# Bank hand-over waits at the head of the final tile loop in a fused two-layer LoRA kernel

A Trainium2 kernel in raw Bass, reviewed for correctness before it was run.

## The reference

~~~python
import numpy as np
import jax
import jax.numpy as jnp
def _softmax(x, axis=-1):
    return jax.nn.softmax(x, axis=axis)
def _gelu(x):
    return jax.nn.gelu(x, approximate=True)
def _silu(x):
    return jax.nn.silu(x)
def _sigmoid(x):
    return jax.nn.sigmoid(x)
def _layernorm(x, axis=-1, eps=1e-05):
    m = jnp.mean(x, axis=axis, keepdims=True)
    v = jnp.var(x, axis=axis, keepdims=True)
    return (x - m) / jnp.sqrt(v + eps)
def _scatter_add(tgt, idx, src, axis=0):
    return tgt.at[idx].add(src)
def _segment_sum(src, seg, n):
    return jax.ops.segment_sum(src, seg, n)
kernel_name = 'mk_cond_resid_d2_seqx_r4_ffe75e'
def setup_inputs(seed: int=0):
    np.random.seed(seed)
    _w = jnp.asarray
    def _rec_inputs():
        import jax
        import jax.numpy as jnp
        _rk = jax.random.key(seed)
        x = -0.000125 + 0.9999 * jax.random.normal(jax.random.fold_in(_rk, 1), (8, 256, 1024), jnp.float32)
        _lenS = 256 - jax.random.randint(jax.random.fold_in(_rk, 7), (8,), 0, max(1, 256 // 4) + 1, jnp.int32)
        _lenS2 = 256 - jax.random.randint(jax.random.fold_in(_rk, 8), (8,), 0, max(1, 256 // 4) + 1, jnp.int32)
        itok_B_0_2 = jax.random.randint(jax.random.fold_in(_rk, 11), (8,), 0, 3, jnp.int32)
        itok_B_0_23 = jax.random.randint(jax.random.fold_in(_rk, 12), (8,), 0, 24, jnp.int32)
        return (x, itok_B_0_2, itok_B_0_23)
    x, itok_B_0_2, itok_B_0_23 = _rec_inputs()
    def _L0_cond_setup():
        import jax, jax.numpy as jnp
        import numpy as np
        B, S, D_IN, D_OUT = (4, 512, 1024, 1024)
        R, NUM_LABELERS = (32, 5)
        LORA_SCALING = 16 / 32
        key = jax.random.key(seed)
        k1, k2, k3, k4, k5 = jax.random.split(key, 5)
        x = jax.random.normal(k1, (B, S, D_IN), dtype=jnp.float32)
        labeler_index = jax.random.randint(k2, (B,), 0, NUM_LABELERS, dtype=jnp.int64)
        W = jax.random.normal(k3, (D_OUT, D_IN), dtype=jnp.float32) * 0.02
        lora_A = jax.random.normal(k4, (NUM_LABELERS, D_IN, R), dtype=jnp.float32) * 0.02
        lora_B_w = jax.random.normal(k5, (D_OUT, R), dtype=jnp.float32) * 0.02
        return {'x': x, 'labeler_index': labeler_index, 'W': W, 'lora_A': lora_A, 'lora_B_w': lora_B_w}
    _L0_cond_all = _L0_cond_setup()
    _L0_cond_in = {k: v for k, v in _L0_cond_all.items() if k in ('W', 'lora_A', 'lora_B_w')}
    del _L0_cond_all
    def _L1_cond_setup():
        import jax, jax.numpy as jnp
        import numpy as np
        R = 16
        ALPHA = 32
        SCALING = ALPHA / R
        SLOTS = 32
        IN_F = 1024
        OUT_F = 1024
        B, T = (8, 256)
        key = jax.random.key(seed)
        k1, k2, k3, k4, k5, k6 = jax.random.split(key, 6)
        x = jax.random.normal(k1, (B, T, IN_F), dtype=jnp.float32)
        adapter_mapping = jax.random.randint(k2, (B,), 0, SLOTS, dtype=jnp.int32)
        W = jax.random.normal(k3, (OUT_F, IN_F), dtype=jnp.float32) * 0.02
        b = jax.random.normal(k4, (OUT_F,), dtype=jnp.float32) * 0.02
        lora_As = jax.random.normal(k5, (SLOTS, IN_F, R), dtype=jnp.float32) * 0.02
        lora_Bs = jax.random.normal(k6, (SLOTS, R, OUT_F), dtype=jnp.float32) * 0.02
        return {'x': x, 'adapter_mapping': adapter_mapping, 'W': W, 'b': b, 'lora_As': lora_As, 'lora_Bs': lora_Bs}
    _L1_cond_all = _L1_cond_setup()
    _L1_cond_in = {k: v for k, v in _L1_cond_all.items() if k in ('W', 'b', 'lora_As', 'lora_Bs')}
    del _L1_cond_all
    return {'x': x, 'itok_B_0_2': itok_B_0_2, 'itok_B_0_23': itok_B_0_23, 'L0_cond_W': _L0_cond_in['W'], 'L0_cond_lora_A': _L0_cond_in['lora_A'], 'L0_cond_lora_B_w': _L0_cond_in['lora_B_w'], 'L1_cond_W': _L1_cond_in['W'], 'L1_cond_b': _L1_cond_in['b'], 'L1_cond_lora_As': _L1_cond_in['lora_As'], 'L1_cond_lora_Bs': _L1_cond_in['lora_Bs']}
def reference(x, itok_B_0_2, itok_B_0_23, L0_cond_W, L0_cond_lora_A, L0_cond_lora_B_w, L1_cond_W, L1_cond_b, L1_cond_lora_As, L1_cond_lora_Bs):
    import jax
    import jax.numpy as jnp
    def _L0_cond_ref(x, labeler_index, W, lora_A, lora_B_w):
        import jax, jax.numpy as jnp
        import numpy as np
        B, S, D_IN, D_OUT = (4, 512, 1024, 1024)
        R, NUM_LABELERS = (32, 5)
        LORA_SCALING = 16 / 32
        base = jnp.einsum('bsi,oi->bso', x, W)
        labelers_A = lora_A[labeler_index]
        low = jnp.einsum('bsi,bir->bsr', x, labelers_A)
        delta = jnp.einsum('bsr,or->bso', low, lora_B_w) * LORA_SCALING
        return base + delta
    def _L1_cond_ref(x, adapter_mapping, W, b, lora_As, lora_Bs):
        import jax, jax.numpy as jnp
        import numpy as np
        R = 16
        ALPHA = 32
        SCALING = ALPHA / R
        SLOTS = 32
        IN_F = 1024
        OUT_F = 1024
        B, T = (8, 256)
        base_out = jnp.einsum('bti,oi->bto', x, W) + b
        A = lora_As[adapter_mapping]
        Bm = lora_Bs[adapter_mapping]
        lora_h = jnp.einsum('bti,bir->btr', x, A)
        lora_out = jnp.einsum('btr,bro->bto', lora_h, Bm)
        return base_out + lora_out * SCALING
    x = x + _L0_cond_ref(x, itok_B_0_2, L0_cond_W, L0_cond_lora_A, L0_cond_lora_B_w)
    x = x + _L1_cond_ref(x, itok_B_0_23, L1_cond_W, L1_cond_b, L1_cond_lora_As, L1_cond_lora_Bs)
    return x
_drawn_inputs = setup_inputs
def setup_inputs(seed=0):
    import zlib
    import numpy as np
    out = dict(_drawn_inputs(seed))
    spreads = {}
    factors = {'L1_cond_b': 5.047}
    for name, (base, spread) in spreads.items():
        noise = np.random.default_rng([zlib.crc32(name.encode()), seed]).standard_normal(out[name].shape)
        drawn = base * np.exp(spread * noise) if base else spread * noise
        out[name] = jnp.asarray(drawn.astype(out[name].dtype))
    for name, factor in factors.items():
        out[name] = (out[name] * factor).astype(out[name].dtype)
    return out
~~~

## The kernel before

This version failed with a data race:

~~~text
PsumBankConflict: PSUM bank conflict (core 0): PE WRITE(bank3) and the earlier DVE READ(bank3) both use PSUM bank 3, partitions 0-31, and nothing orders them: the earlier instruction is DVE instruction #75 and engine PE is only synchronized with DVE instructions through #72. Two engines may not access one 2048-byte PSUM bank within the same 32-partition quadrant at the same time, reads included and whether or not their bytes overlap (here partitions 0-127 on DVE and 0-127 on PE): the bank is one single-ported RAM per partition and the hardware does not arbitrate. On trn2 the NEFF runs to completion and NRT reports TRAINIUM_NC_ERROR_TYPE_PSUM_COLLISION (NRT_EXEC_COMPLETED_WITH_ERR, code 1004), a colliding read can return corrupted data and a colliding Activation or DVE write is mostly dropped; measured for every pairing of a PE write, an Activation read or write and a DVE read or write in one block, clean across quadrants and across banks. Order the two with a semaphore wait, or put them on different banks. (neuron-cc's scheduler fences such pairs, in a pass concourse does not run; Tile serializes the accesses to each PSUM bank.)
Prior Instruction I-1098 : DVE TensorTensor wait:S[s_act]>=58 out=[dt.float32r@MB_52_set+4912:[[9728, 128], [1, 512]]] in=[dt.float32@bank3_set:[[512, 128], [1, 512]], dt.float32@MB_52_set+48:[[9728, 128], [1, 512]]] op=AluOpType.subtract  update:S[s_dve]++1
[cut]
~~~

~~~python
from contextlib import ExitStack
import concourse.bass as bass
from concourse import mybir
ACT = mybir.ActivationFunctionType
ALU = mybir.AluOpType
BF16 = mybir.dt.bfloat16
F32 = mybir.dt.float32
F32R = mybir.dt.float32r
I32 = mybir.dt.int32
B, T, D, RA, RB, NL, NS = 8, 256, 1024, 32, 16, 5, 32
S0, S1 = 0.5, 2.0
K = D // 128
NT = B * 2
U = RA + RB
CH = 280
MBW = 512 + 2 * U
RW = 2 * D + U
NWARM = 8
class Order:
    def __init__(self, names):
        self.names = list(names)
        self.at = {n: i + 1 for i, n in enumerate(self.names)}
        assert len(self.at) == len(self.names)
def split_pieces(m):
    return [(0, 256), (256, 512), (512, 1024)] if m == 0 else [(0, 1024)]
def early_loads():
    out = []
    for m in range(K):
        out.append(("C0", m, 0))
        for p in range(len(split_pieces(m))):
            out.append(("A", m, p))
        if m == 2:
            out.append(("B0", 0, 0))
        if m == 4:
            out.append(("A1", 0, 0))
        if m >= 4:
            out.append(("C1", 2 * (m - 4), 0))
            out.append(("C1", 2 * (m - 4) + 1, 0))
    out.append(("B1", 0, 0))
    return out
def lora_kernel(nc, xT, w0, w1T, la, lb, las, lbs, bias, i0, i1, out):
    LOADS = early_loads()
    pe_names = (
        [("P1", i) for i in range(K)] + [("GT", c) for c in range(3)] + [("BP", c) for c in range(2)]
        + [("TR", j) for j in range(2)] + [("TB", g, c) for g in range(2) for c in range(2)]
        + [("P2s", m) for m in range(K - 1)] + [("P2", i) for i in range(K)]
    )
    for t in range(NT):
        pe_names += [("U", t), ("UT", t), ("Z1", t), ("Z2", t)]
    pe_at = Order(pe_names).at
    act_prog, dve_prog = [], []
    for kind, m, p in LOADS:
        if kind == "A":
            lo, hi = split_pieces(m)[p]
            if lo <= 128 * m < hi:
                dve_prog.append(("I", kind, m))
        if (kind == "C0" and m < 4) or (kind == "C1" and m >= 4):
            dve_prog.append(("I", kind, m))
        act_prog.append(("H", kind, m, p))
        if kind == "B0":
            act_prog.append(("ZB",))
        dve_prog.append(("L", kind, m, p))
        if kind == "B0":
            dve_prog.append(("LB",))
    for i in range(K):
        act_prog.append(("MH", 0, i))
        dve_prog.append(("ML", 0, i))
    dve_prog += [("TM",)]
    act_prog += [("TMH",), ("GTS", 0), ("GTS", 1)]
    dve_prog += [("TML",), ("GTS", 2)]
    for c in range(2):
        act_prog.append(("BT", c))
        dve_prog.append(("BR", c))
    act_prog += [("BQ", 1), ("BQ", 2), ("BQ", 3)]
    for j in range(2):
        act_prog.append(("GH", j))
        dve_prog.append(("GL", j))
    for g in range(2):
        for c in range(2):
            dve_prog.append(("RG", g, c))
    for g in range(2):
        act_prog.append(("RH", g))
        dve_prog.append(("RL", g))
    act_prog.append(("bH",))
    dve_prog.append(("bL",))
    for h in range(2):
        act_prog.append(("xH", 0, h))
        dve_prog.append(("xL", 0, h))
    def slots(b):
        act_prog.extend([("aH", b), ("gH", b)])
        dve_prog.extend([("aL", b), ("gL", b)])
    slots(0)
    slots(1)
    for i in range(K):
        act_prog.append(("MH", 1, i))
        dve_prog.append(("ML", 1, i))
    for t in range(NT):
        b, h = divmod(t, 2)
        act_prog += [("UH", t), ("ST", t)]
        dve_prog += [("UL", t)]
        if b + 1 < B:
            act_prog.append(("xH", b + 1, h))
            dve_prog.append(("xL", b + 1, h))
            if h == 0 and b >= 1:
                slots(b + 1)
        dve_prog += [("zU", t), ("zO", t)]
        act_prog += [("zF", t)]
        if t == NT - 1:
            dve_prog.append(("zG", t))
    act_at, dve_at = Order(act_prog).at, Order(dve_prog).at
    P2BANK = [3, 4, 1, 2, 5, 6, 7, 0]
    SETS = [(3, 4, 1), (2, 5, 6)]
    TBANK = [7, 0]
    ctx = ExitStack()
    with ctx:
        sem = lambda n: ctx.enter_context(nc.semaphore(n))
        base = -(-nc.sbuf_base // 64) * 64
        arena = ctx.enter_context(nc.sbuf_tensor("arena", [128, (nc.sbuf_usable_end - base) // 4 - 16], F32))
        used = [0]
        def at(name, shape, dt, offset):
            return nc.alloc_sbuf_tensor_at(name, [128] + shape, dt, offset=base + offset)
        def region(size):
            o = used[0]
            used[0] += size
            return o
        ABLK, CBLK = 2144 * 4, 4096
        oA = region(K * ABLK)
        oC1 = region(K * CBLK)
        oCM = region(2 * K * MBW * 4)
        oMA = region(2 * K * 512 * 4)
        oRG = region(16384)
        oB1 = region(8192)
        oGHL = region(8192)
        oS = region(3072)
        oID = region(512)
        oMK = region(64)
        oUS = region(1024)
        assert base + used[0] <= nc.sbuf_usable_end
        A = at("A", [K, 2144], F32R, oA)
        C1 = at("C1", [K, 2, 512], F32R, oC1)
        C0 = at("C0", [K, 2, 512], F32R, oCM)
        MB = at("MB", [2, K, MBW], F32R, oCM)
        gts = at("gts", [D], F32, oCM + 32768)
        ZB = at("ZB", [K, 64], F32R, oCM + 32768 + 4096)
        Rg = at("Rg", [2, D], F32, oCM)
        Brep = at("Brep", [D], F32, oCM + 8192)
        Bt = at("Bt", [D], F32, oCM + 12288)
        braw = at("braw", [D], F32, oCM + 16384)
        bHL = at("bHL", [2, D], F32R, oCM + 20480)
        MA = at("MA", [2, K, 512], F32R, oMA)
        rawA = [at(f"rawA{i}", [D], F32, oMA + 4096 * i) for i in range(4)]
        rawC = [at(f"rawC{i}", [512], F32, oMA + 16384 + 2048 * i) for i in range(4)]
        rawB0 = at("rawB0", [K, RA], F32, oMA + 24576)
        rawA1 = at("rawA1", [B, K, RB], F32, oMA + 25600)
        RG = at("RG", [2, 2, D], F32R, oRG)
        A1 = at("A1", [2, K, B * RB], F32R, oRG)
        rawB1 = at("rawB1", [D], F32, oRG + 8192)
        B1 = at("B1", [2, D], F32R, oB1)
        G = at("G", [2, K, B * RB], F32R, oGHL)
        warm = at("warm", [512], BF16, oGHL)
        Tm = at("Tm", [B, RA], F32, oS)
        THL = at("THL", [2, B, RA], F32R, oS + 1024)
        rawA0 = [at(f"rawA0{i}", [K, RA], F32, oS + 1024 * i) for i in range(2)]
        ST = [at(f"ST{i}", [128], F32R, oS + 2048 + 512 * i) for i in range(2)]
        ident = at("ident", [128], F32, oID)
        mask = at("mask", [B], F32, oMK)
        US = [at(f"US{i}", [128], F32R, oUS + 512 * i) for i in range(2)]
        XHL = [at(f"XHL{i}", [2, K, T], F32R, oA + ABLK * 3 * i) for i in range(2)]
        xraw = [at(f"xraw{i}", [K, T], F32, oA + ABLK * (3 * i + 2)) for i in range(2)]
        zo = [at(f"zo{i}", [D], F32, oA + ABLK * 6 + 4096 * i) for i in range(4)]
        R = [at(f"R{i}", [RW], F32R, oC1 + CBLK * 3 * i) for i in range(2)]
        bank = [ctx.enter_context(nc.psum_tensor(f"bank{i}", [128, 512], F32)) for i in range(8)]
        s_pe, s_act, s_dve = sem("s_pe"), sem("s_act"), sem("s_dve")
        s_pool = sem("s_pool")
        d_A = [sem(f"d_A{i}") for i in range(4)]
        d_A0p = [sem(f"d_A0p{i}") for i in range(3)]
        d_C = [sem(f"d_C{i}") for i in range(4)]
        d_B0, d_A1, d_B1, d_bias = sem("d_lb"), sem("d_las"), sem("d_lbs"), sem("d_bias")
        d_x = [sem(f"d_x{i}") for i in range(2)]
        d_a0 = [sem(f"d_a0{i}") for i in range(2)]
        d_R = [sem(f"d_R{i}") for i in range(2)]
        d_z = [sem(f"d_z{i}") for i in range(4)]
        pool_at = Order(["warm", "id0", "ident", "mk0", "mk1", "mask", "zb", "us0", "us1", "R0", "R1"]).at
        c_index = {}
        for kind, m, _ in LOADS:
            if kind in ("C0", "C1"):
                c_index[kind, m] = len(c_index)
        c_order = sorted(c_index, key=c_index.get)
        def last_a(m):
            return len(split_pieces(m)) - 1
        R_DMAS = {b: (80 if b < 2 else 64) for b in range(B)}
        def r_ready(b):
            return sum(R_DMAS[c] for c in range(b % 2, b + 1, 2))
        block = ctx.enter_context(nc.Block())
        @block.gpsimd
        def _(eng):
            eng.memset(warm[:, :], 0.0).then_inc(s_pool, 1)
            eng.memset(ident[:, :], 0.0).then_inc(s_pool, 1)
            eng.wait_ge(s_pool, pool_at["id0"])
            eng.affine_select(out=ident[:, :], in_=ident[:, :], compare_op=ALU.not_equal, fill=1.0, base=0,
                              pattern=[[-1, 128]], channel_multiplier=1).then_inc(s_pool, 1)
            eng.memset(mask[:, :], S0).then_inc(s_pool, 1)
            eng.wait_ge(s_pool, pool_at["mk0"])
            eng.affine_select(out=mask[:, :], in_=mask[:, :], compare_op=ALU.is_ge, fill=0.0, base=0,
                              pattern=[[-RB, B]], channel_multiplier=1).then_inc(s_pool, 1)
            eng.wait_ge(s_pool, pool_at["mk1"])
            eng.affine_select(out=mask[:, :], in_=mask[:, :], compare_op=ALU.is_ge, fill=0.0, base=RB - 1,
                              pattern=[[RB, B]], channel_multiplier=-1).then_inc(s_pool, 1)
            eng.memset(ZB[:, :, 0:RA].bitcast(F32), 0.0).then_inc(s_pool, 1)
            for i in range(2):
                eng.memset(US[i][:, 0:U].bitcast(F32), 0.0)
                eng.memset(US[i][:, U:U + 1].bitcast(F32), 1.0)
                eng.memset(US[i][:, U + 1:128].bitcast(F32), 0.0).then_inc(s_pool, 1)
            for i in range(2):
                eng.wait_ge(s_pe, pe_at["P2s", 3 * i + 2])
                eng.memset(R[i][:, :].bitcast(F32), 0.0).then_inc(s_pool, 1)
        @block.sync
        def _(eng):
            def load(kind, m, p):
                if kind == "A":
                    lo, hi = split_pieces(m)[p]
                    if m >= 4:
                        eng.wait_ge(s_dve, dve_at["L", "A", m - 4, last_a(m - 4)])
                    s = d_A0p[p] if m == 0 else d_A[m % 4]
                    eng.dma_start(rawA[m % 4][:, lo:hi], w0[128 * m:128 * (m + 1), lo:hi]).then_inc(s, 16)
                elif kind in ("C0", "C1"):
                    n = c_index[kind, m]
                    if n >= 4:
                        k0, m0 = c_order[n - 4]
                        eng.wait_ge(s_dve, dve_at["L", k0, m0, 0])
                    o = 512 * (kind == "C1")
                    eng.dma_start(rawC[n % 4][:, :], w1T[128 * m:128 * (m + 1), o:o + 512]).then_inc(d_C[n % 4], 16)
                elif kind == "B0":
                    eng.dma_start(rawB0[:, :, :], lb).then_inc(d_B0, 16)
                elif kind == "A1":
                    for b in range(B):
                        eng.dma_start(rawA1[:, b, :, :], las[bass.ds(ia1[b], 1), :, :, :].rearrange(
                            "o p k r -> p (o k) r")).then_inc(d_A1, 16)
                elif kind == "B1":
                    for b in range(B):
                        eng.dma_start(rawB1[RB * b:RB * (b + 1), :], lbs[bass.ds(ia1[b], 1), :, :].rearrange(
                            "o r n -> (o r) n")).then_inc(d_B1, 16)
            ia0, ia1 = [], []
            for n, (kind, m, p) in enumerate(LOADS):
                if kind == "A1":
                    for b in range(B):
                        ia1.append(eng.value_load(i1[0:1, b:b + 1], min_val=0, max_val=NS - 1))
                load(kind, m, p)
            for b in range(B):
                ia0.append(eng.value_load(i0[0:1, b:b + 1], min_val=0, max_val=NL - 1))
            def load_a0(b):
                if b >= 2:
                    eng.wait_ge(s_dve, dve_at["aL", b - 2])
                eng.dma_start(rawA0[b % 2][:, :, :], la[bass.ds(ia0[b], 1), :, :, :].rearrange(
                    "o p k r -> p (o k) r")).then_inc(d_a0[b % 2], 16)
            def load_x(b):
                if b >= 2:
                    eng.wait_ge(s_dve, dve_at["xL", b - 2, 1])
                eng.dma_start(xraw[b % 2][:, :, :], xT[b]).then_inc(d_x[b % 2], 16)
            def load_r(b):
                g, q = divmod(b, 4)
                s = d_R[b % 2]
                def move(o, i):
                    eng.dma_start(o.bitcast(F32), i.bitcast(F32)).then_inc(s, 16)
                if b < 2:
                    eng.wait_ge(s_pool, pool_at[f"R{b}"])
                    move(R[b % 2][48:49, 0:2 * D], bHL[0:1, :, :].rearrange("p a n -> p (a n)"))
                else:
                    eng.wait_ge(s_pe, pe_at["Z2", 2 * (b - 2) + 1])
                u = RG[32 * q:32 * q + 32, g, :, :]
                v = B1[RB * b:RB * (b + 1), :, :]
                move(R[b % 2][0:32, 0:2 * D], u.rearrange("p a n -> p (a n)"))
                move(R[b % 2][64:96, 0:D], u[:, 0, :])
                move(R[b % 2][32:48, 0:2 * D], v.rearrange("p a n -> p (a n)"))
                move(R[b % 2][96:112, 0:D], v[:, 0, :])
            def store(t):
                if t < NT - 1:
                    eng.wait_ge(s_act, act_at["zF", t])
                    eng.wait_ge(s_dve, dve_at["zO", t])
                    eng.dma_start(out[128 * t:128 * (t + 1), :], zo[t % 4][:, :]).then_inc(d_z[t % 4], 16)
                else:
                    eng.wait_ge(s_dve, dve_at["zO", t])
                    eng.dma_start(out[128 * t:128 * (t + 1), 512:D], zo[t % 4][:, 512:D]).then_inc(d_z[t % 4], 16)
                    eng.wait_ge(s_act, act_at["zF", t])
                    eng.wait_ge(s_dve, dve_at["zG", t])
                    eng.dma_start(out[128 * t:128 * (t + 1), 0:512], zo[t % 4][:, 0:512]).then_inc(d_z[t % 4], 16)
            eng.wait_ge(s_pe, pe_at["BP", 1])
            eng.dma_start(braw[0:1, :], bias).then_inc(d_bias, 16)
            eng.wait_ge(s_pe, pe_at["TB", 1, 1])
            load_a0(0)
            load_a0(1)
            eng.wait_ge(s_pe, pe_at["P2s", 2])
            load_x(0)
            eng.wait_ge(s_act, act_at["bH",])
            eng.wait_ge(s_dve, dve_at["bL",])
            load_r(0)
            eng.wait_ge(s_pe, pe_at["P2s", 5])
            load_x(1)
            load_r(1)
            for t in range(NT):
                b, h = divmod(t, 2)
                if t >= 1:
                    store(t - 1)
                if h == 0 and b >= 1 and b + 1 < B:
                    load_r(b + 1)
                if h == 0 and b + 2 < B:
                    load_a0(b + 2)
                    load_x(b + 2)
            store(NT - 1)
            for i in range(4):
                eng.wait_ge(d_z[i], 16 * (NT // 4 + (i == (NT - 1) % 4)))
        def parts(kind, m, p):
            if kind == "A":
                lo, hi = split_pieces(m)[p]
                s, v = (d_A0p[p], 16) if m == 0 else (d_A[m % 4], 16 * (m // 4 + (m % 4 != 0)))
                return rawA[m % 4][:, lo:hi], A[:, m, lo:hi], A[:, m, 1088 + lo:1088 + hi], s, v
            if kind in ("C0", "C1"):
                n = c_index[kind, m]
                c = C0 if kind == "C0" else C1
                return rawC[n % 4][:, :], c[:, m, 0, :], c[:, m, 1, :], d_C[n % 4], 16 * (n // 4 + 1)
            if kind == "B0":
                return rawB0[:, :, :], A[:, :, D:D + RA], A[:, :, D + RA:D + 2 * RA], d_B0, 16
            if kind == "A1":
                h, l = (A1[:, x, :, :].rearrange("p k (b r) -> p b k r", b=B) for x in range(2))
                return rawA1[:, :, :, :], h, l, d_A1, 16 * B
            return rawB1[:, :], B1[:, 0, :], B1[:, 1, :], d_B1, 16 * B
        def slot(b, x):
            o = 0 if b % 2 == 0 else U + 512
            return MB[:, x, :, o:o + RA], MB[:, x, :, o + RA:o + U]
        def u_cols(t):
            o = 0 if (t // 2) % 2 == 0 else CH - U
            return slice(o, o + U)
        def z_cols(t):
            if (t // 2) % 2 == 0:
                return slice(U, CH), slice(512, 744), slice(744, D)
            return slice(0, CH - U), slice(792, D), slice(512, 792)
        @block.scalar
        def _(eng):
            def copy(o, i, scale=1.0):
                return eng.activation(o, i, ACT.Copy, scale=scale)
            for op in act_prog:
                k = op[0]
                if k == "H":
                    _, kind, m, p = op
                    raw, h, _, s, v = parts(kind, m, p)
                    eng.wait_ge(s, v)
                    if ("I", kind, m) in dve_at:
                        lo, hi = split_pieces(m)[p] if kind == "A" else (0, 512)
                        if kind != "A" or lo <= 128 * m < hi:
                            eng.wait_ge(s_dve, dve_at["I", kind, m])
                    ins = copy(h, raw, S1 if kind == "B1" else 1.0)
                elif k == "ZB":
                    eng.wait_ge(s_pool, pool_at["zb"])
                    ins = copy(ZB[:, :, RA:2 * RA], rawB0[:, :, :])
                elif k == "MH":
                    _, c, i = op
                    if c == 0:
                        eng.wait_ge(s_pe, pe_at["P1", i])
                        if i == 0:
                            eng.wait_ge(s_dve, dve_at["L", *LOADS[-1]])
                        ins = copy(MA[:, 0, i, :], bank[i][:, :])
                    else:
                        eng.wait_ge(s_pe, pe_at["P2", i])
                        ins = copy(MB[:, 0, i, U:U + 512], bank[P2BANK[i]][:, :])
                elif k == "TMH":
                    eng.wait_ge(s_dve, dve_at["TM",])
                    ins = copy(THL[:, 0, :, :], Tm[:, :, :])
                elif k == "GTS":
                    c = op[1]
                    eng.wait_ge(s_pe, pe_at["GT", c])
                    ins = copy(gts[:, 352 * c:352 * (c + 1)], bank[c][:, 0:352])
                elif k == "BT":
                    c = op[1]
                    eng.wait_ge(s_pe, pe_at["BP", 1])
                    ins = copy(Bt[0:32, 512 * c:512 * (c + 1)], bank[3 + c][32:64, :], S0)
                elif k == "BQ":
                    q = op[1]
                    eng.wait_ge(s_dve, dve_at["BR", 1])
                    ins = copy(Brep[32 * q:32 * q + 32, :], Brep[0:32, :])
                elif k == "GH":
                    j = op[1]
                    eng.wait_ge(s_pe, pe_at["TR", j])
                    ins = copy(G[:, 0, 4 * j:4 * j + 4, :].rearrange("p k n -> p (k n)"), bank[1 + j][:, :])
                elif k == "RH":
                    g = op[1]
                    eng.wait_ge(s_dve, dve_at["RG", g, 1])
                    ins = copy(RG[:, g, 0, :], Rg[:, g, :])
                elif k == "bH":
                    eng.wait_ge(d_bias, 16)
                    ins = copy(bHL[0:1, 0, :], braw[0:1, :])
                elif k == "xH":
                    _, b, h = op
                    if h == 0:
                        eng.wait_ge(d_x[b % 2], 16 * (b // 2 + 1))
                    if b >= 2:
                        eng.wait_ge(s_pe, pe_at["Z2", 2 * (b - 2) + h])
                    elif b == 1:
                        eng.wait_ge(s_pe, pe_at["P2s", 4])
                    ins = copy(XHL[b % 2][:, 0, :, 128 * h:128 * (h + 1)], xraw[b % 2][:, :, 128 * h:128 * (h + 1)])
                elif k == "aH":
                    b = op[1]
                    eng.wait_ge(d_a0[b % 2], 16 * (b // 2 + 1))
                    if b >= 2:
                        eng.wait_ge(s_pe, pe_at["U", 2 * (b - 2) + 1])
                    else:
                        eng.wait_ge(d_R[0], r_ready(0))
                        eng.wait_ge(d_R[1], r_ready(1))
                        eng.wait_ge(s_dve, dve_at["RL", 1])
                    ins = copy(slot(b, 0)[0], rawA0[b % 2][:, :, :])
                elif k == "gH":
                    b = op[1]
                    ins = copy(slot(b, 0)[1], G[:, 0, :, RB * b:RB * (b + 1)].bitcast(F32))
                elif k == "UH":
                    t = op[1]
                    eng.wait_ge(s_pe, pe_at["U", t])
                    if t >= 2:
                        eng.wait_ge(s_pe, pe_at["UT", t - 2])
                    elif t == 0:
                        eng.wait_ge(s_pool, pool_at["us1"])
                    ins = copy(US[t % 2][:, 0:U], bank[SETS[t % 2][0]][:, u_cols(t)])
                elif k == "ST":
                    t = op[1]
                    eng.wait_ge(s_pe, pe_at["UT", t])
                    if t >= 2:
                        eng.wait_ge(s_pe, pe_at["Z2", t - 2])
                    ins = copy(ST[t % 2][:, :], bank[TBANK[t % 2]][:, 0:128])
                elif k == "zF":
                    t = op[1]
                    eng.wait_ge(s_pe, pe_at["Z2", t])
                    if t >= 4:
                        eng.wait_ge(d_z[t % 4], 16 * (t // 4))
                    w = 256 if t == NT - 1 else 512
                    ins = copy(zo[t % 4][:, 0:w], bank[SETS[t % 2][2]][:, 0:w])
                ins.then_inc(s_act, 1)
        @block.vector
        def _(eng):
            def rest(o, i, h):
                return eng.tensor_tensor(o, i, h.bitcast(F32), ALU.subtract)
            eye = ident[:, :]
            for op in dve_prog:
                k = op[0]
                if k == "I":
                    _, kind, m = op
                    p = 0
                    if kind == "A":
                        p = [n for n, (lo, hi) in enumerate(split_pieces(m)) if lo <= 128 * m < hi][0]
                    raw, _, _, s, v = parts(kind, m, p)
                    o = (128 * m - (split_pieces(m)[p][0] if kind == "A" else 0)) % (D if kind == "A" else 512)
                    eng.wait_ge(s, v)
                    eng.wait_ge(s_pool, pool_at["ident"])
                    ins = eng.tensor_tensor(raw[:, o:o + 128], raw[:, o:o + 128], eye, ALU.add)
                elif k == "L":
                    _, kind, m, p = op
                    raw, h, l, s, v = parts(kind, m, p)
                    eng.wait_ge(s_act, act_at["H", kind, m, p])
                    if kind == "B1":
                        ins = eng.scalar_tensor_tensor(out=l, in0=raw, scalar=S1, in1=h.bitcast(F32),
                                                       op0=ALU.mult, op1=ALU.subtract)
                    else:
                        ins = rest(l, raw, h)
                elif k == "LB":
                    ins = rest(A[:, :, 1088 + D:1088 + D + RA], rawB0[:, :, :], A[:, :, D:D + RA])
                elif k == "ML":
                    _, c, i = op
                    eng.wait_ge(s_act, act_at["MH", c, i])
                    if c == 0:
                        ins = rest(MA[:, 1, i, :], bank[i][:, :], MA[:, 0, i, :])
                    else:
                        ins = rest(MB[:, 1, i, U:U + 512], bank[P2BANK[i]][:, :], MB[:, 0, i, U:U + 512])
                elif k == "TM":
                    eng.wait_ge(s_pe, pe_at["GT", 2])
                    eng.wait_ge(s_pool, pool_at["mask"])
                    ins = eng.tensor_tensor(Tm[:, :, :], bank[2][:, 320:352].unsqueeze(1).to_broadcast([128, B, RA]),
                                            mask[:, :].unsqueeze(2).to_broadcast([128, B, RA]), ALU.mult)
                elif k == "TML":
                    eng.wait_ge(s_act, act_at["TMH",])
                    ins = rest(THL[:, 1, :, :], Tm[:, :, :], THL[:, 0, :, :])
                elif k == "GTS":
                    ins = eng.tensor_copy(gts[:, 704:D], bank[2][:, 0:320])
                elif k == "BR":
                    c = op[1]
                    eng.wait_ge(s_act, act_at["BT", c])
                    ins = eng.scalar_tensor_tensor(out=Brep[0:32, 512 * c:512 * (c + 1)], in0=bank[3 + c][0:32, :],
                                                   scalar=S0, in1=Bt[0:32, 512 * c:512 * (c + 1)],
                                                   op0=ALU.mult, op1=ALU.add)
                elif k == "GL":
                    j = op[1]
                    eng.wait_ge(s_act, act_at["GH", j])
                    v = [G[:, x, 4 * j:4 * j + 4, :].rearrange("p k n -> p (k n)") for x in range(2)]
                    ins = rest(v[1], bank[1 + j][:, :], v[0])
                elif k == "RG":
                    _, g, c = op
                    eng.wait_ge(s_pe, pe_at["TB", g, c])
                    eng.wait_ge(s_act, act_at["BQ", 3])
                    ins = eng.tensor_tensor(Rg[:, g, 512 * c:512 * (c + 1)], bank[(5 + 2 * g + c) % 8][:, :],
                                            Brep[:, 512 * c:512 * (c + 1)], ALU.add)
                elif k == "RL":
                    g = op[1]
                    eng.wait_ge(s_act, act_at["RH", g])
                    ins = rest(RG[:, g, 1, :], Rg[:, g, :], RG[:, g, 0, :])
                elif k == "bL":
                    eng.wait_ge(s_act, act_at["bH",])
                    ins = rest(bHL[0:1, 1, :], braw[0:1, :], bHL[0:1, 0, :])
                elif k == "xL":
                    _, b, h = op
                    eng.wait_ge(s_act, act_at["xH", b, h])
                    c = slice(128 * h, 128 * (h + 1))
                    ins = rest(XHL[b % 2][:, 1, :, c], xraw[b % 2][:, :, c], XHL[b % 2][:, 0, :, c])
                elif k == "aL":
                    b = op[1]
                    eng.wait_ge(s_act, act_at["aH", b])
                    ins = rest(slot(b, 1)[0], rawA0[b % 2][:, :, :], slot(b, 0)[0])
                elif k == "gL":
                    b = op[1]
                    ins = eng.tensor_copy(slot(b, 1)[1], G[:, 1, :, RB * b:RB * (b + 1)].bitcast(F32))
                elif k == "UL":
                    t = op[1]
                    eng.wait_ge(s_act, act_at["UH", t])
                    ins = rest(US[t % 2][:, 64:64 + U], bank[SETS[t % 2][0]][:, u_cols(t)], US[t % 2][:, 0:U])
                elif k in ("zU", "zO"):
                    t = op[1]
                    eng.wait_ge(s_pe, pe_at["Z1", t])
                    if t >= 4:
                        eng.wait_ge(d_z[t % 4], 16 * (t // 4))
                    src, du, do = z_cols(t)
                    if k == "zU":
                        ins = eng.tensor_copy(zo[t % 4][:, du], bank[SETS[t % 2][0]][:, src])
                    else:
                        ins = eng.tensor_copy(zo[t % 4][:, do], bank[SETS[t % 2][1]][:, 0:CH])
                elif k == "zG":
                    t = op[1]
                    eng.wait_ge(s_act, act_at["zF", t])
                    ins = eng.tensor_copy(zo[t % 4][:, 256:512], bank[SETS[t % 2][2]][:, 256:512])
                ins.then_inc(s_dve, 1)
        @block.tensor
        def _(eng):
            mm = eng.matmul
            signals = []
            def done(ins, *name):
                signals.append(name)
                ins.then_inc(s_pe, 1)
            eng.wait_ge(s_pool, pool_at["warm"])
            for _ in range(NWARM):
                mm(bank[7][:, :], warm[:, 0:128], warm[:, :], start=True, stop=True)
            AH = lambda m, lo, hi: A[:, m, lo:hi]
            AL = lambda m, lo, hi: A[:, m, 1088 + lo:1088 + hi]
            for m in range(K):
                eng.wait_ge(s_act, act_at["H", "C0", m, 0])
                for i in range(K):
                    c = slice(128 * i, 128 * (i + 1))
                    p = [n for n, (lo, hi) in enumerate(split_pieces(m)) if lo <= 128 * i < hi][0]
                    first = 128 * i == split_pieces(m)[p][0]
                    if first:
                        eng.wait_ge(s_act, act_at["H", "A", m, p])
                    mm(bank[i][:, :], AH(m, c.start, c.stop), C0[:, m, 0, :], start=(m == 0), stop=False)
                    if i == 0:
                        eng.wait_ge(s_dve, dve_at["L", "C0", m, 0])
                    mm(bank[i][:, :], AH(m, c.start, c.stop), C0[:, m, 1, :], start=False, stop=False)
                    if first:
                        eng.wait_ge(s_dve, dve_at["L", "A", m, p])
                    ins = mm(bank[i][:, :], AL(m, c.start, c.stop), C0[:, m, 0, :], start=False, stop=(m == K - 1))
                    if m == K - 1:
                        done(ins, "P1", i)
            eng.wait_ge(s_act, act_at["H", "A1", 0, 0])
            eng.wait_ge(s_dve, dve_at["L", "A1", 0, 0])
            eng.wait_ge(s_dve, dve_at["LB",])
            for c in range(3):
                o = 352 * c
                eng.wait_ge(s_dve, dve_at["ML", 0, c])
                for n, (x, a) in enumerate(((0, AL), (1, AH), (0, AH))):
                    for m in range(K):
                        ins = mm(bank[c][:, 0:352], A1[:, x, m, :], a(m, o, o + 352),
                                 start=(n == 0 and m == 0), stop=(n == 2 and m == K - 1))
                done(ins, "GT", c)
            eng.wait_ge(s_act, act_at["ZB",])
            for c in range(2):
                C = (C0, C1)[c]
                eng.wait_ge(s_dve, dve_at["ML", 0, 3 + c])
                if c == 1:
                    eng.wait_ge(s_dve, dve_at["L", "C1", K - 1, 0])
                for m in range(K):
                    mm(bank[3 + c][0:64, :], A[:, m, D:D + 64], C[:, m, 0, :], start=(m == 0), stop=False)
                    ins = mm(bank[3 + c][0:64, :], ZB[:, m, :], C[:, m, 1, :], start=False, stop=(m == K - 1))
                done(ins, "BP", c)
            eng.wait_ge(s_act, act_at["GTS", 1])
            eng.wait_ge(s_dve, dve_at["GTS", 2])
            for j in range(2):
                for n in range(4):
                    i = 4 * j + n
                    ins = eng.transpose(bank[1 + j][:, 128 * n:128 * (n + 1)], gts[:, 128 * i:128 * (i + 1)], ident[:, :])
                done(ins, "TR", j)
            eng.wait_ge(s_dve, dve_at["TML",])
            eng.wait_ge(s_dve, dve_at["L", "B1", 0, 0])
            eng.wait_ge(s_dve, dve_at["ML", 0, K - 1])
            for g in range(2):
                for c in range(2):
                    bk = bank[(5 + 2 * g + c) % 8]
                    for n, (x, y) in enumerate(((0, 1), (1, 0), (0, 0))):
                        ins = mm(bk[:, :], THL[:, x, 4 * g:4 * g + 4, :].rearrange("p b r -> p (b r)"),
                                 B1[:, y, 512 * c:512 * (c + 1)], start=(n == 0), stop=(n == 2))
                    done(ins, "TB", g, c)
            free = {3: ("BR", 0), 4: ("BR", 1), 1: ("GL", 0), 2: ("GL", 1),
                    5: ("RG", 0, 0), 6: ("RG", 0, 1), 7: ("RG", 1, 0), 0: ("RG", 1, 1)}
            for m in range(K):
                for i in range(K):
                    bk = bank[P2BANK[i]]
                    if m == 0:
                        eng.wait_ge(s_dve, dve_at[free[P2BANK[i]]])
                    c = (128 * i, 128 * (i + 1))
                    mm(bk[:, :], AH(m, *c), C1[:, m, 0, :], start=(m == 0), stop=False)
                    mm(bk[:, :], AH(m, *c), C1[:, m, 1, :], start=False, stop=False)
                    ins = mm(bk[:, :], AL(m, *c), C1[:, m, 0, :], start=False, stop=(m == K - 1))
                    if m == K - 1:
                        done(ins, "P2", i)
                if m < K - 1:
                    done(ins, "P2s", m)
            for t in range(NT):
                b, h = divmod(t, 2)
                even = b % 2 == 0
                bU, bO, bF = (bank[n] for n in SETS[t % 2])
                x = lambda p, k: XHL[b % 2][:, p, k, 128 * h:128 * (h + 1)]
                r = R[b % 2]
                def passes(bk, M, o, w, order, lead=None, before=()):
                    for n, (px, pm) in enumerate(((1, 0), (0, 1), (0, 0))):
                        if n in dict(before):
                            dict(before)[n]()
                        for k in order:
                            if lead is not None:
                                lead(n, k)
                            ins = mm(bk[:, 0:w], x(px, k), M[:, pm, k, o:o + w],
                                     start=(n == 0 and k == order[0]), stop=False, skip_group_check=True)
                    return ins
                def delta(bk, o, w, stop=True):
                    mm(bk[:, 0:w], ST[t % 2][:, :], r[:, D + o:D + o + w], start=False, stop=False,
                       skip_group_check=True)
                    return mm(bk[:, 0:w], ST[t % 2][:, :], r[:, o:o + w], start=False, stop=True,
                              skip_group_check=True)
                def m_ready(n, k):
                    if t == 0 and n == 0:
                        eng.wait_ge(s_act, act_at["MH", 1, k])
                    if t == 0 and n == 1:
                        eng.wait_ge(s_dve, dve_at["ML", 1, k])
                eng.wait_ge(s_dve, dve_at["xL", b, h])
                if h == 0:
                    eng.wait_ge(s_dve, dve_at["gL", b])
                    eng.wait_ge(s_act, act_at["gH", b])
                if t >= 2:
                    eng.wait_ge(s_dve, dve_at["zU", t - 2])
                elif t == 1:
                    eng.wait_ge(s_dve, dve_at["ML", 1, P2BANK.index(SETS[1][0])])
                ins = passes(bU, MB, 0 if even else MBW - CH, CH, range(K), lead=m_ready)
                done(ins, "U", t)
                if t >= 2:
                    eng.wait_ge(s_dve, dve_at["zO", t - 2])
                elif t == 1:
                    eng.wait_ge(s_dve, dve_at["ML", 1, P2BANK.index(SETS[1][1])])
                def turn():
                    eng.wait_ge(s_dve, dve_at["UL", t])
                    if t >= 2:
                        eng.wait_ge(s_act, act_at["ST", t - 2])
                    else:
                        eng.wait_ge(s_dve, dve_at["ML", 1, P2BANK.index(TBANK[t])])
                    ins = eng.transpose(bank[TBANK[t % 2]][:, 0:128], US[t % 2][:, :].bitcast(F32), ident[:, :])
                    done(ins, "UT", t)
                passes(bO, MB, CH if even else U, CH, range(K), before=((2, turn),))
                if t >= 2:
                    eng.wait_ge(s_act, act_at["zF", t - 2])
                elif t == 1:
                    eng.wait_ge(s_dve, dve_at["ML", 1, P2BANK.index(SETS[1][2])])
                def early():
                    eng.wait_ge(s_act, act_at["ST", t])
                    eng.wait_ge(d_R[b % 2], r_ready(b))
                    delta(bU, 464 if even else 792, CH)
                    done(delta(bO, 744 if even else 512, CH), "Z1", t)
                passes(bF, MA, 0, 512, [4, 5, 6, 7, 0, 1, 2, 3], before=((1, early),))
                done(delta(bF, 0, 512), "Z2", t)
            assert signals == [tuple(n) for n in pe_names]
_INS = ["xT", "w0", "w1T", "la", "lb", "las", "lbs", "bias", "i0", "i1"]
def kernel(**inputs):
    import numpy as np
    import concourse.bacc as bacc
    from concourse.bass_utils import run_bass_kernel_spmd
    g = {n: np.asarray(v) for n, v in inputs.items()}
    c = np.ascontiguousarray
    arrays = {
        "xT": c(g["x"].reshape(B, T, K, 128).transpose(0, 3, 2, 1)),
        "w0": c(g["L0_cond_W"]),
        "w1T": c(g["L1_cond_W"].T),
        "la": c(g["L0_cond_lora_A"].reshape(NL, K, 128, RA).transpose(0, 2, 1, 3)),
        "lb": c(g["L0_cond_lora_B_w"].reshape(K, 128, RA).transpose(1, 0, 2)),
        "las": c(g["L1_cond_lora_As"].reshape(NS, K, 128, RB).transpose(0, 2, 1, 3)),
        "lbs": c(g["L1_cond_lora_Bs"]),
        "bias": c(g["L1_cond_b"].reshape(1, D)),
        "i0": c(g["itok_B_0_2"].reshape(1, B)),
        "i1": c(g["itok_B_0_23"].reshape(1, B)),
    }
    nc = bacc.Bacc("TRN2", target_bir_lowering=False, num_devices=1)
    args = [nc.dram_tensor(n, arrays[n].shape, mybir.dt.from_np(arrays[n].dtype), kind="ExternalInput").ap()
            for n in _INS]
    out = nc.dram_tensor("out", (B * T, D), F32, kind="ExternalOutput").ap()
    lora_kernel(nc, *args, out)
    r = run_bass_kernel_spmd(nc, [arrays], core_ids=[0])
    return r.results[0]["out"].reshape(B, T, D)
~~~

## The change

The kernel folds both residual LoRA layers into one 1024-wide product matrix plus a small per-batch low-rank term, and splits fp32r operands into high and low parts for accuracy. The final loop over 16 row tiles reuses the PSUM banks in which the second half of the product matrix was accumulated. The edit makes tile 0, like tile 1, wait for VectorE's last read of each bank it is about to overwrite. Later tiles keep waiting for the reads of tile t-2.

~~~diff
--- before.py
+++ after.py
@@ -645,16 +645,16 @@
                     eng.wait_ge(s_dve, dve_at["gL", b])
                     eng.wait_ge(s_act, act_at["gH", b])
                 if t >= 2:
                     eng.wait_ge(s_dve, dve_at["zU", t - 2])
-                elif t == 1:
-                    eng.wait_ge(s_dve, dve_at["ML", 1, P2BANK.index(SETS[1][0])])
+                else:
+                    eng.wait_ge(s_dve, dve_at["ML", 1, P2BANK.index(SETS[t][0])])
                 ins = passes(bU, MB, 0 if even else MBW - CH, CH, range(K), lead=m_ready)
                 done(ins, "U", t)
                 if t >= 2:
                     eng.wait_ge(s_dve, dve_at["zO", t - 2])
-                elif t == 1:
-                    eng.wait_ge(s_dve, dve_at["ML", 1, P2BANK.index(SETS[1][1])])
+                else:
+                    eng.wait_ge(s_dve, dve_at["ML", 1, P2BANK.index(SETS[t][1])])
                 def turn():
                     eng.wait_ge(s_dve, dve_at["UL", t])
                     if t >= 2:
                         eng.wait_ge(s_act, act_at["ST", t - 2])
@@ -664,10 +664,10 @@
                     done(ins, "UT", t)
                 passes(bO, MB, CH if even else U, CH, range(K), before=((2, turn),))
                 if t >= 2:
                     eng.wait_ge(s_act, act_at["zF", t - 2])
-                elif t == 1:
-                    eng.wait_ge(s_dve, dve_at["ML", 1, P2BANK.index(SETS[1][2])])
+                else:
+                    eng.wait_ge(s_dve, dve_at["ML", 1, P2BANK.index(SETS[t][2])])
                 def early():
                     eng.wait_ge(s_act, act_at["ST", t])
                     eng.wait_ge(d_R[b % 2], r_ready(b))
                     delta(bU, 464 if even else 792, CH)
~~~

## The check

The check is the build for the chip, then a run in the instruction-level simulator with its race detector on. The run must end, and the outputs must be finite and agree with the reference within bounds. The ways it can end:

A. it passes
B. a data race: two accesses to the same memory (SBUF, PSUM or DRAM) that nothing orders, a PSUM bank conflict among them
C. a semaphore race: a wait that different increments can meet, or an increment or clear that is not ordered with a wait and can change what the wait sees
D. deadlock or hang: instructions wait on each other for ever, whether the build finds the cycle, the simulator stops, or the run times out
E. NaN or inf turns up in an output or on the way
F. wrong values: finite, but they differ from the reference by more than the check allows
G. a read of memory that was never written or still holds another tile's data, or an access out of bounds
H. the build refuses the kernel: no space, an operand or instruction that the hardware rules do not allow, or a check of the builder such as low-precision accumulation
I. the chip stops the program with an error

## The review, before the run

**The reported conflict.** DVE #75 is `("ML", 1, 0)`. There are 46 load-phase entries, 8 first-half `ML`, and 20 more through `gL` of slot 1, which makes 74. It waits `s_act` >= 58, which is `MH 1 0`. TensorE had observed only #72, `gL` of batch 0. The new `else` waits on `ML 1, P2BANK.index(SETS[t][0])`, and for t=0 this is bank 3, index 0, DVE #75. Banks 4 and 1 map to indices 1 and 2. The ScalarE read `MH 1 0` is ordered too, because `ML` waits for it and `m_ready` waits directly.

**Deadlock from the new wait.** `ML 1 0` follows `slots(1)` on VectorE. `aH` needs `d_R[0]` and `d_R[1]` at 80. Those need the Pool memsets, gated by `P2s 2` and `P2s 5`. All of P2 is already issued on TensorE, so nothing upstream depends on tile 0. The second and third new waits are already satisfied, because pass n=1 of U at t=0 waits every `ML 1 k`.

**PSUM, tiles 0..15.**
- bU: U, then `UH` (waits U), then `UL` (waits `UH`). The delta write comes after `turn` waited `UL` and `early` waited `ST t`. `zU` waits Z1, and U at t+2 waits `zU`.
- bO: Z1 is signalled on the last bO delta, `zO` waits it, and t+2 waits `zO`.
- bF: Z2, then `zF`, and t+2 waits `zF`. At t=15 `zG` waits `zF`, so the two readers of one bank are ordered.
- TBANK 7 and 0: `ML 1 6` and `ML 1 7` for t<2, then `ST t-2`.
- Accumulation: one `start` per bank per tile, and no other group is open in that bank. The PSUM skill page permits a synchronised read of a partial sum, which `UH` and `UL` rely on.

**SBUF reuse.**
- `XHL` half h is rewritten after `Z2 2(b-2)+h`, its last reader.
- The MB slots at 0:48 and 560:608 are read only by the U pass. Even O reads 280:560 and odd O reads 48:328. `aH` waits `U 2(b-2)+1`.
- `US` waits `UT t-2`, and `ST` waits `Z2 t-2`.
- `xraw` and `rawA0` reloads wait `xL` and `aL`.
- `R` reload waits `Z2 2(b-2)+1`.
- MB overwrites `bHL`, and `aH` first waits both `d_R` totals, so the DMA reads have landed.
- R0 spans 8384 bytes, C1 blocks 0..2, and R1 spans blocks 3..5. This matches the two `P2s` gates.

**Semaphore counts.** `d_R` gets 5×16 for b<2 and 4×16 later, and `r_ready` sums these. The next set is issued only after the waits on the previous one. `d_z[i]` reaches 64, and `d_z[3]` reaches 80 through the split last store; the final wait matches. For t < 15, `zo` reuse at 16*(t//4) has no younger store in flight. The `pe_names` order U, UT, Z1, Z2 matches the `done` calls.

**Uninitialised reads.** `US` is memset on all 128 columns, and UH at t=0 waits `us1`. `R` is memset over all 2096 columns. The odd-batch low delta ends at D+792+280 = 2096, exactly RW. The U columns take an unwanted but finite addend after their last read. `zo` columns 512:1024 are covered as 232+280 in either order.

**Values.** Product columns 0:512 come from MA and 512:1024 from MB. Identity is added into both factors. S0 sits in `mask` and `Brep`, and S1 sits in `B1`. Row 48 of the transposed U is 1 and meets the bias row. Rows 64:112 supply low×high. Dropping low×low is harmless.

**Least trusted place.** The tile loop after t=0's first matmul deserves the least trust, since the earlier run stopped there and showed nothing about it. Its R padding rows reach TensorE only transitively: Pool, then SP, then DMA, then the `d_R` wait. That chain is complete in the code.

Chances: A 88%, B 4%, C 1%, D 1%, E 1%, F 3%, G 1%, H 0.5%, I 0.5%.

Forecast: A

## The result

The version passed the check.

## Why

**The bank hand-over at tile 0.** The earlier run decides the cause. It named DVE #75, a subtract reading bank 3 behind `S[s_act]>=58`, while PE was synchronised with DVE only through #72.

The program lists give the same numbers. The load phase makes 46 DVE entries: 29 `L`, 1 `LB` and 16 `I`. The 8 first-half `ML` bring it to 54. `TM`, `TML`, `GTS`, two `BR`, two `GL`, four `RG`, two `RL`, `bL`, two `xL` and two pairs of slot copies add 20, which makes 74. So #75 is `("ML", 1, 0)`. #72 is `gL` of batch 0, the target of `eng.wait_ge(s_dve, dve_at["gL", b])`.

In the old code tile 0 then waited only for `MH 1 0`, the ScalarE read of bank 3, before its first matmul. The VectorE read of the same bank follows that ScalarE read, so it was still open. The new branch waits on `dve_at["ML", 1, P2BANK.index(SETS[t][0])]`, which for t = 0 is 75. `ML` itself waits for `MH`, so this one wait covers both readers.

**The other two new waits.** During tile 0's U group, `m_ready` already waits for `ML 1 k` for every k in pass n = 1. That happens before the bO and bF groups start, so by the code these two waits are met on arrival. A version with the first new wait but without these two was not run.

**No cycle from the wait.** `ML 1 0` needs `P2 0` and the slot copies. The slot copies need both `d_R` totals, which need `P2s 2`, `P2s 5` and the Pool memsets. TensorE issues all of P2 before the tile loop. Had any of those gates named a signal of tile 0, TensorE would have waited for itself.

**Later tiles.** U at t waits `zU` of t-2, O waits `zO`, and F waits `zF`. At the last tile `zG` waits `zF`, so ScalarE and VectorE do not read one bank together. Dropping that wait would leave these two readers of one bank unordered.

**The overlay of MB on small buffers.** `braw` occupies bytes 16384 to 20480 of its region. The MB row for k = 7 starts at 7 × 2432 = 17024, so `aH` of batch 0 writes into it. On `s_dve`, `aH` waits directly only for `RL 1` (#67), yet `bL` (#68) still reads `braw`. The order comes through SP: `eng.wait_ge(s_dve, dve_at["bL",])` stands before `load_r(0)`, and `aH` waits `d_R[0]` at 80. Without that SP wait, or without both `d_R` waits in `aH` (either one gives this order), the two would be unordered.

**Values and counts.** The odd batches' low delta ends at 1024 + 792 + 280 = 2096, which equals `RW`. `d_z[3]` ends at 80, because the last tile is stored in two parts, and the final wait asks for 80.

**Not settled.** The pass confirms the whole program for the inputs used. It does not show which of these orders has slack, and no other part was left out in a run.

## On a chip

The pass covers ordering and values in the simulator; nothing shown comes from a chip, so the precision of the `float32r` products and the timing there stay open. The Trainium skill's page "PSUM — Partial Sum Buffer" says a synchronised read in the middle of an accumulation group is allowed, which `UH` and `UL` need. It also says that a colliding bank access lets the run finish with status 1004 and mostly wrong read data, so the order checked here matters there too.

## The review in hindsight

The review was right. The deciding step was to turn the tool's #75 and #72 into `("ML", 1, 0)` and `gL` of batch 0 by counting. It then checked that the new branch resolves to bank 3, index 0. Its second good step was to look for a cycle: it traced `aH` back through `d_R` and the Pool memsets to `P2s` signals that TensorE had already issued. It also saw that the second and third waits change nothing.

One gap is real. It closed the MB overlay with "MB overwrites `bHL`, and `aH` first waits both `d_R` totals", but did not mention `braw`. There the direct wait of `aH` falls one VectorE instruction short of the last reader, and SP's wait on `bL` before `load_r(0)`, reached through the `d_R` waits, closes it. The `d_R` waits that the review named make it safe, so the forecast does not suffer.

## What to carry to other kernels

When a PSUM bank passes from one phase to the next, list every engine that reads it in the old phase and check that the first new matmul waits, directly or through a chain, for the last read of each. A wait for the earlier of two readers leaves the later one open, as the earlier run showed. Check the first trips of a loop separately, because waits on t-2 do not exist there. After adding a wait, follow all that its producer needs back to the waiting engine, and check that none of it is a signal issued after the new wait.
